# A change to a kernel

A Trainium2 kernel in raw Bass. Each change is traced through the code before it is run; then its result is given, and at the end why.

## The inputs

From the reference program:

~~~python
kernel_name = 'mk_gnn_ffn_d1_gnn_r8_0ffe34'
~~~

The reference program's inputs, by name, type and shape:

~~~text
x: float32 [6250, 256]
src: int32 [100000]
dst: int32 [100000]
L0_gnn_W: float32 [256, 256]
L0_gnn_att_src: float32 [8, 32]
L0_gnn_att_dst: float32 [8, 32]
L0_gnn_bias: float32 [256]
L0_gnn_ln_scale: float32 [256]
L0_gnn_ln_bias: float32 [256]
L0_ffn_W_gat: float32 [256, 16]
L0_ffn_att_src: float32 [4, 4]
L0_ffn_att_dst: float32 [4, 4]
L0_ffn_b_gat: float32 [16]
L0_ffn_ln_gamma: float32 [16]
L0_ffn_ln_beta: float32 [16]
L0_ffn_W1: float32 [4, 256, 512]
L0_ffn_b1: float32 [4, 512]
L0_ffn_W2: float32 [4, 512, 256]
L0_ffn_b2: float32 [4, 256]
L0_ffn_edge_index: int32 [2, 131072]
~~~

## The kernel

This version passes the check below. Parts that the changes do not touch are left out, as marked.

~~~python
import concourse.bass as bass
from concourse import mybir
from contextlib import ExitStack
N = 6250
T = 49
NP = T * 128
D = 256
BLK = 128
CH = 4
NSL = 4
CG = 8
HB = 512
HC = 560
HW = HC + 50
LAST = N - 1 - 48 * 128
ONE = 2.0 ** 124 * 1024 / 1052
SPREAD = 16.0
PRE2 = 8
LATE = 3
class Tick:
    def __init__(self, sem):
        self.sem, self.n = sem, 0
    def one(self):
        self.n += 1
        return self.sem, 1
    def now(self):
        return self.sem, self.n
class Graph:
    pass
def build(nc, x_d, src_d, dst_d, W_d, as_d, ad_d, bias_d, lns_d, lnb_d, Wg_d, gas_d, gad_d, bg_d, gam_d, bet_d,
# ... lines 31 to 33 left out
    ALU = mybir.AluOpType
    ACT = mybir.ActivationFunctionType
    X = mybir.AxisListType.X
    ctx = ExitStack()
    with ctx:
        def sb(name, shape, dt=f32):
            return ctx.enter_context(nc.sbuf_tensor(name, shape, dt))
        def pb(name, shape, dt=f32):
            return ctx.enter_context(nc.psum_tensor(name, shape, dt))
        def sem(name):
            return ctx.enter_context(nc.semaphore(name))
        def sems(names):
            return [sem(n) for n in names.split()]
        flags = sb("flags", [1, 16], i32)
        g1, g2 = Graph(), Graph()
        g1.n, g1.E, g1.J, g1.H, g1.C = 1, 100000, 782, 8, 32
        g2.n, g2.E, g2.J, g2.H, g2.C = 2, 131072, 1024, 4, 4
        for q in (g1, g2):
# ... lines 52 to 58 left out
            q.table = nc.dram_tensor(f"table{q.n}", (NP, q.P), f32).ap()
            q.asrc = nc.dram_tensor(f"asrc{q.n}", (NP, q.H), f32).ap()
            q.tm_d = nc.dram_tensor(f"tm{q.n}", (2 * q.K * 128,), i16).ap()
            q.dl = sb(f"dl{q.n}", [128, q.NCH])
            q.dl16 = sb(f"dlh{q.n}", [128, q.NCH], f16) if q.n == 2 else None
            q.tab = sb(f"tab{q.n}", [128, (T + 1) * 2 * q.H])
            q.tmf = sb(f"tmr{q.n}", [128, 2 * q.K * 128], i16)
            q.tm = q.tmf[0:1, :]
# ... lines 67 to 72 left out
        PAIRED = (NC1 - T + 1) // CG * CG
        NSUM1 = PAIRED // 2 + NC1 - PAIRED
        def sums_in(c):
            return c // 2 if c <= PAIRED else PAIRED // 2 + c - PAIRED
        SECT = [41, 42] + list(range(45, NC2 // W2, 3)) + [NC2 // W2]
        NSEC = len(SECT) - 1
        idx1f = sb("idx1", [128, 1664])
        g1.idx = idx1f[:, 0:NC1].bitcast(u32)
        g2.idx = sb("idx2", [128, NC2], u32)
        slots1 = nc.dram_tensor("slots1", (NC1 * BLK, 2), i32).ap()
        rowS_d = nc.dram_tensor("rowS", (J1, BLK), i32).ap()
        rowD_d = nc.dram_tensor("rowD", (J1, BLK), i32).ap()
        cu_d = nc.dram_tensor("cu1", (BLK, T), f32).ap()
        eu_d = nc.dram_tensor("eu1", (T, BLK), f32).ap()
        tu_d = nc.dram_tensor("tu1", (T,), f32).ap()
        Y_d = nc.dram_tensor("Y", (25, 4, 128, 2 * D), f32).ap()
        big = sb("big", [128, (T + 1) * g1.R])
        x_f = sb("x_sb", [128, T * D])
        x_sb = x_f[:, :].rearrange("p (t d) -> p t d", d=D)
        acc1 = big[:, :].rearrange("p (t r) -> p t r", r=g1.R)
        acc2f = sb("acc2", [128, (T + 1) * g2.AR])
        acc2 = acc2f[:, :].rearrange("p (t r) -> p t r", r=g2.AR)
        xT = acc1
        early = sb("early", [128, 4608])
        Wt = early[:, 0:512].rearrange("p (k d) -> p k d", k=2)
        attB = early[:, 512:1024].rearrange("p (k d) -> p k d", k=2)
        fold = early[:, 1024:1536].rearrange("p (k d) -> p k d", k=2)
        xn = early[:, 1536:2048].rearrange("p (k d) -> p k d", k=2)
        xTb = early[:, 2048:2560].rearrange("p (s k n) -> p s k n", s=2, k=2)
        hrow = [early[:, 2560:2824], early[:, 2824:3088], big[:, 12288:12552], big[:, 12552:12816]]
        Wx1 = early[:, 3088:3632].rearrange("p (k d) -> p k d", k=2)
        biasB, lnsB, lnbB = early[:, 3632:3888], early[:, 3888:4144], early[:, 4144:4400]
        Wx2 = sb("Wx2", [128, 2, 24])
        gatB = sb("gatB", [128, 2, 16])
        gB = sb("gB", [128, 3, 16])
        b2B = sb("b2B", [128, 4, D])
        b1c = sb("b1c", [128, 4, 4])
        iota = sb("iota", [128, 128])
        ident = sb("ident", [128, 128])
        ident16 = sb("ident16", [128, 128], b16)
        tri = sb("tri", [128, 128])
# ... lines 114 to 132 left out
        nb1 = sb("nb1", [128, T])
        asall = sb("asall", [128, T, 8])
        mv3, rs3, nb3 = mv1, rs1, nb1
        Gb = sb("Gb", [128, NSL, CH, g1.R])
        Sall = sb("Sall", [128, 3072])
        Sb = Sall[:, 0:2048].rearrange("p (s c n) -> p s c n", s=NSL, c=CH)
        DR = Sall[:, 2048:3072].bitcast(f16).rearrange("p (s n) -> p s n", s=2)
# ... lines 140 to 142 left out
        G1 = [z.rearrange("p (c r) -> p c r", c=CG) for z in
              [Gb[:, :, :, :].rearrange("p s c r -> p (s c r)")[:, CG * g1.R * n:CG * g1.R * (n + 1)] for n in range(2)] +
              [early[:, 1200:1200 + CG * g1.R]]]
        tab31f = early[:, 0:1200].bitcast(b16)
        tab31 = tab31f.rearrange("p (t w h) -> p t w h", w=3, h=16)
        rest31 = Sall[:, 0:800].rearrange("p (t h) -> p t h", h=16)
        adt = sb("adt", [128, CG, 16])
        dlT_d = nc.dram_tensor("dlT1", (K1 * 128, 128), f16).ap()
        bst = Sall[:, 392:392 + 6 * T].rearrange("p (t w) -> p t w", w=6)
        tab3 = g2.dl[:, 0:600].bitcast(b16).rearrange("p (t w h) -> p t w h", w=3, h=8)
        rest3 = Sall[:, 0:400].rearrange("p (t h) -> p t h", h=8)
        ad2 = big[:, T * g1.R:T * g1.R + 128].rearrange("p (c h) -> p c h", h=8)
        sums2 = [asall[:, :, :].rearrange("p t h -> p (t h)")[:, 160 * n:160 * n + 160].rearrange("p (c r) -> p c r", r=20)
                 for n in range(2)]
        zb = sb("zb", [128, NSL, CH, 8])[:, :, :, :]
        zc = sb("zc", [128, NSL, CH, 8])[:, :, :, :]
        rec1 = Sall[:, 0:392].rearrange("p (t h) -> p t h", h=8)
        me, mr, mx = (early[:, 768 * n:768 * n + 768].rearrange("p (s d) -> p s d", s=3) for n in range(3))
        mx3 = early[:, 2304:2816].rearrange("p (s d) -> p s d", s=2)
        hrow2 = early[:, 2816:3328].rearrange("p (s t r) -> p s t r", s=2, t=8)
        bias3, lnb3 = early[:, 4400:4528].bitcast(b16), early[:, 3632:3760].bitcast(b16)
        b3rest, b3part, b3row = Gb[:, 0, 0, 0:256], Gb[:, 1, 0, 0:128].bitcast(b16), Gb[:, 2, 0, 0:128].bitcast(b16)
        ones16 = sb("ones16", [128, 128], b16)
        pbank = [pb(f"pb{i}", [128, 512]) for i in range(8)]
        sbank = [pbank[2], pbank[3], pbank[4]]
        z1b, z1c = (z.rearrange("p s c h -> p (s c h)").rearrange("p (s c h) -> p s c h", s=2, c=CG) for z in (zb, zc))
        def tmp(i, dt, n=1024):
            ap = big[:, i * 1024:i * 1024 + n]
            return ap.bitcast(dt) if dt != f32 else ap
        def xtmp(i, dt, n=1024):
            ap = x_f[:, i * 1024:i * 1024 + n]
            return ap.bitcast(dt) if dt != f32 else ap
# ... lines 175 to 185 left out
        FIRST = 4
        xgroups = [(0, FIRST), (FIRST, 10), (10, 20), (20, 34), (34, T)]
        XEND = [hi - 1 for _, hi in xgroups]
        def stats_by(i):
            return min(FIRST + 2 * (i + 1), i + 20, T)
        XDONE = [min(i for i in range(T) if stats_by(i) >= hi) for _, hi in xgroups]
        NB = 8
# ... lines 193 to 206 left out
        CT = [x_f[:, 7680 + 64 * n:7744 + 64 * n].bitcast(f16) for n in range(2)]
# ... lines 208 to 219 left out
        def turn_at(k):
            return 5 * k + 2
        def column(j):
            return j // HB * HB + j % 16 * (HB // 16) + j % HB // 16
        def hot_at(g):
            return 5 * (g // 4) + g % 4 + 3
        def hot_bank(g):
            return pbank[7 if g < HB // 4 + 2 else 5]
# ... lines 228 to 236 left out
        dlT2_d = nc.dram_tensor("dlT2", (K2 * 128, 128), f16).ap()
        tab3f = g2.dl[:, 0:600].bitcast(b16)
        tabw = g2.dl[:, 600:984].bitcast(b16).rearrange("p (s n) -> p s n", s=2)
        z2 = [z.rearrange("p s c h -> p (s c h)")[:, 0:64].rearrange("p (c h) -> p c h", h=4) for z in (zb, zc)]
        hh = early[:, 0:4096].rearrange("p (s f n) -> p s f n", s=2, f=4)
        Yb = [z.rearrange("p (t d) -> p t d", t=2)
              for z in (idx1f[:, 0:512], idx1f[:, 512:1024], idx1f[:, 1024:1536])]
        NYB = len(Yb)
        groups = [(4 * i, 4) for i in range(12)] + [(48, 1)]
        blk = [(ei, gi) for ei in range(4) for gi in range(13)]
        Yr = [z.rearrange("p (e t d) -> p e t d", e=4, t=2) for z in
              [big[:, 2048 * n:2048 * n + 2048] for n in range(6)] +
              [early[:, 2048 * n:2048 * n + 2048] for n in range(2)] +
              [Gbf[:, 2048 * n:2048 * n + 2048] for n in range(2)]]
        NY = len(Yr)
# ... lines 252 to 258 left out
        def outs(n):
            return min(8 * (n + 1 - len([k for k in pe_pairs if k <= n])), 4 * (T - len(pe_tiles)))
        def wait_read(e, n):
            if n in pe_pairs:
                e.wait_ge(p_dn, len(downs) + pe_tiles.index((n, 1)) + 1)
            else:
                e.wait_ge(v_out, outs(n))
        l_e1, l_e2, l_w, l_row, l_blk, p_tm, s_map1, s_map2, p_hot = sems("l_e1 l_e2 l_w l_row l_blk p_tm s_map1 s_map2 p_hot")
        l_h = sems("l_h0 l_h1 l_h2 l_h3")
        s_c, s_v, s_stage, s_cnt, p_tot, s_pair, s_flag, s_fold = sems(
            "s_c s_v s_stage s_cnt p_tot s_pair s_flag s_fold")
        a_rs, s_mv, s_nb, a_xn, p_tr, v_xT, p_ft, a_hc, v_tw = sems("a_rs s_mv s_nb a_xn p_tr v_xT p_ft a_hc v_tw")
        l_e1d, l_wa = sems("l_e1d l_wa")
        s_pk, p_pk, s_map, p_map, s_ready, s_tab = sems("s_pk p_pk s_map p_map s_ready s_tab")
# ... lines 273 to 287 left out
        tail2 = dict(zip(names2.split(), sems(" ".join(n + "z" for n in names2.split()))))
        main2["l_g"], tail2["l_g"] = sems("l_gg0 l_gg1 l_gg2"), sems("l_gz0 l_gz1 l_gz2")
        main2["l_dr"], tail2["l_dr"] = sems("l_dq0 l_dq1"), sems("l_dz0 l_dz1")
        p_d2, a_d2, l_d2 = sems("p_d2 a_d2 l_d2")
        l_w1, l_y = sems("l_w10 l_w11"), sems("l_y0 l_y1 l_y2")
        p_up, a_gel, p_dn, v_y = sems("p_up a_gel p_dn v_y")
        s_sc, a_sc, v_out, l_o = sems("s_sc a_sc v_out l_o")
        l_yr = sems("l_yr0 l_yr1 l_yr2 l_yr3 l_yr4 l_yr5")
        l_y2 = l_yr + l_x2[0:4]
        zl = acc1[:, 0:T, 256:260]
        prod = Sall[:, 1024:1024 + 16 * T].rearrange("p (t h c) -> p t h c", t=T, c=4)
        DONE2 = SECT[0] * W2
        map1_bank = ((5, 6), (7, 4))
        def sort_order():
            yield 2000, [("keys",)]
            for b in range(T):
                yield 500, [("cmask", b)]
            for n in range(4):
                yield 3000, [("offsets", n)]
            yield 6000, [("map",)]
            yield 4000, [("tails",)]
            for w in range(2):
                yield 1500, [("row", w)]
            for b in range(T + 1):
                yield 2000, ([("pmask", b)] if b < T else []) + ([("pick", b - 1)] if b else [])
            for n in range(7):
                yield 4500, [("fields", n)]
            for n in range(9):
                yield 3300, [("codes", n)]
            yield 3000, [("lanes",)]
            for j in range(2 * HB + 8):
                ops = [("place", j - 8)] if j >= 8 else []
                if j < 2 * HB:
                    ops += [("turn", j // 16)] if j % 16 == 0 else [("hot", j // 4)] if j % 4 == 2 else []
                if 6 <= j < 2 * HB + 6:
                    ops.append(("onehots", j - 6))
                yield 400, ops
                if j == HB + 7:
                    for n in range(4):
                        yield 3000, [("decode", 0, n)]
            for n in range(4):
                yield 3000, [("decode", 1, n)]
# ... lines 330 to 339 left out
        def sort_at(n):
            return sort_slots[n] if n < len(sort_slots) else []
        def ffn_order():
            def up(bi):
                for f in range(4):
                    if groups[blk[bi][1]][1] == 4:
                        yield [("up", bi, f, 0)]
                        yield [("up", bi, f, 1)]
                    else:
                        yield [("up", bi, f, 0), ("up", bi, f, 1)]
            def down(bi):
                for j in range(groups[blk[bi][1]][1]):
                    yield [("down", bi, j)]
# ... lines 353 to 364 left out
        def ffn_at(n):
            return [op for s in ffn_steps[taken[n]:taken[n + 1]] for op in s] if n >= 0 else []
# ... lines 367 to 379 left out
        def sp_tile_map(sp, q, made, value, lt, ll):
            sp.wait_ge(made, value)
            for w in range(2):
                for k in range(q.K):
                    sp.dma_start(q.tm_d[(w * q.K + k) * 128:(w * q.K + k + 1) * 128].rearrange("(p o) -> p o", o=1),
                                 tci[:, w, k:k + 1]).then_inc(lt, 16)
            sp.wait_ge(lt, 16 * 2 * q.K)
            sp.dma_start(q.tm, q.tm_d.rearrange("(a n) -> a n", a=1)).then_inc(ll, 16)
# ... lines 388 to 406 left out
        def sp_rows2(sp, m, n, base):
            r = n - 2 * base
            if r >= 2:
                sp.wait_ge(m["v_st"], r - 1)
            sp.dma_start(DR2[:, n % 2, :], dlT2_d[8 * n:8 * n + 8, :].rearrange("c n -> (c n)").partition_broadcast(128)).then_inc(
                m["l_dr"][n % 2], 16)
# ... lines 413 to 456 left out
        def sync_program(sp):
            def edges_in(buf, ap, o, done):
                n = g1.E - 127 * J1 - o
                for lo, hi in ((0, 112), (112, 127)):
                    sp.dma_start(buf[lo:hi, :], ap[o + lo * J1:o + hi * J1].rearrange("(p j) -> p j", j=J1)).then_inc(done, 16)
                sp.dma_start(buf[127:128, 0:n], ap[o + 127 * J1:g1.E].rearrange("(p j) -> p j", p=1)).then_inc(done, 16)
# ... lines 463 to 483 left out
            for i in range(T):
                sp.wait_ge(a_hc, i + 1)
                sp.dma_start(g1.table[128 * i:128 * i + 128, :], hrow[i % 4]).then_inc(l_h[i % 4], 16)
                if i == 8:
                    sp.dma_start(Wx2[:, :, 0:16], Wg_d.rearrange("(k p) n -> p k n", p=128), **slow).then_inc(l_w, 16)
# ... lines 489 to 498 left out
            sp_true_peaks(sp, g1, 2, 1)
            sp.wait_ge(v_tw, T)
            sp.dma_start(src2, ei_d[0, :].rearrange("(p j) -> p j", j=J2)).then_inc(l_e2, 16)
            sp.dma_start(dst2, ei_d[1, :].rearrange("(p j) -> p j", j=J2)).then_inc(l_e2, 16)
# ... lines 503 to 523 left out
            for g in range(len(GE)):
                n = GE[g] - GL[g] + 1
                sp.wait_ge(a_mid, a_at[("hc", g)])
                sp.dma_start(g2.table[128 * GL[g]:128 * GE[g] + 128, :].rearrange("(t p) r -> p t r", p=128),
                             hrow2[:, g % 2, 0:n, :]).then_inc(l_h[g % 2], 16)
            sp_true_peaks(sp, g2, 3, 1 + 1)
            sp.wait_ge(l_d2, 32)
# ... lines 531 to 549 left out
            def yload(n):
                k = 1 if n == 24 else 2
                if n >= NY:
                    wait_read(sp, n - NY)
                sp.dma_start(Yr[n % NY][:, :, 0:k, :].rearrange("p e t d -> p e (t d)"),
                             Y_d[n, :, :, 0:k * D].rearrange("e p c -> p e c")).then_inc(l_y2[n % NY], 16)
# ... lines 556 to 570 left out
        def sp_true_peaks(sp, q, flagged, ready):
            reg = sp.alloc_register(f"sp_peak{q.n}")
            sp.wait_ge(s_flag, flagged)
            sp.load([reg], flags[0:1, q.n:q.n + 1])
            with sp.If_ne(reg, 0):
                sp.wait_ge(s_ready, ready)
                sp.dma_start(q.asrc.rearrange("(t p) h -> p t h", p=128), asall[:, :, 0:q.H]).then_inc(l_ta[q.n - 1], 16)
            sp.free_register(reg)
        def g_true_peaks(g, q, flagged, ready):
# ... lines 580 to 606 left out
        def pool_program(g):
# ... lines 608 to 655 left out
            for k in range(4):
                g.wait_ge(l_h[k], 16 * (13 if k == 0 else 12))
            for i in range(NG1):
                if i == 3:
# ... lines 660 to 668 left out
            for kind, n in mid_g:
# ... lines 670 to 694 left out
                if kind == "p3":
                    g.tensor_scalar(t, mv[:, o, 0], -1.0, None, ALU.mult).then_inc(*gc.one())
                    g.wait_ge(*gc.now())
                    g.tensor_tensor(nb3[:, o], t, rs[:, o], ALU.mult).then_inc(g_mid, 1)
            g.wait_ge(l_h[0], 16 * 17)
            g.wait_ge(l_h[1], 16 * 15)
            reg, rn = g.alloc_register("g_tail"), g.alloc_register("g_tailn")
            g.wait_ge(s_tails, NSEC)
# ... lines 703 to 706 left out
                g_edges2(g, tail2, SECT[0], SECT[1], SECT[0])
                for n in range(1, NSEC):
                    g.load([rn], flags[0:1, 4 + n:5 + n])
                    with g.If_ne(rn, 0):
                        g_edges2(g, tail2, SECT[n], SECT[n + 1], SECT[0])
            g.free_register(rn)
            g.free_register(reg)
        def a_features(a, q, i, m, rs, nb):
            if i < T:
                if m >= 2:
                    a.wait_ge(p_tr, m - 1)
                a.activation(xn[:, i % 2, :], x_sb[:, i, :], ACT.Identity, scale=rs[:, i:i + 1], bias=nb[:, i:i + 1]).then_inc(a_xn, 1)
            if 0 <= i - 2 < T:
                m2 = m - 2
                a.wait_ge(p_ft, m2 + 1)
                if m2 >= 4:
                    a.wait_ge(l_h[m2 % 4], 16 * (m2 // 4))
                a.copy(asall[:, m2, 0:8], pbank[2 + m2 % 2][:, 256:264])
                a.copy(hrow[m2 % 4], pbank[2 + m2 % 2][:, 0:q.R]).then_inc(a_hc, 1)
        def a_sort(a, op):
            if op[0] == "turn":
                k = op[1]
                a.wait_ge(p_hot, turn_at(k))
                a.copy(CT[k % 2], hot_bank(4 * k)[:, 0:128]).then_inc(a_av, 1)
            if op[0] == "hot":
                g = op[1]
                a.wait_ge(p_hot, hot_at(g))
                if g >= 4:
                    a.wait_ge(p_pl, 4 * (g - 3))
                a.activation(Av[g % 4], hot_bank(g)[:, :], ACT.Relu).then_inc(a_av, 1)
        def a_ffn(a, op):
            if op[0] == "up" and op[3] == 1:
                _, bi, f, _ = op
                ei, gi = blk[bi]
                n, nt, b = 4 * bi + f, groups[gi][1], 5 + (4 * bi + f) % 2
                a.wait_ge(p_up, n + 1)
                if bi >= 2:
                    a.wait_ge(p_dn, last_down[bi - 2] + 1)
                a.activation(hh[:, bi % 2, f, 0:nt * 128], pbank[b][:, 0:nt * 128], ACT.Gelu,
                             bias=b1c[:, ei, f:f + 1]).then_inc(a_gel, 1)
        def a_edges2(a, m, lo, hi, base, fill, tag):
            regs = [a.alloc_register(f"acr{tag}_{k}") for k in range(W2)]
            nf = 0
            def tables(i, u):
                r = i - base
                a.load(regs[u * CH:u * CH + CH], g2.tm[0:1, i * W2 + u * CH:i * W2 + u * CH + CH])
                if u == 0 and r >= 2:
                    a.wait_ge(m["p_ad"], 4 * (r - 2) + 4)
                for k in range(u * CH, u * CH + CH):
                    t = a.copy(tabw[:, i % 2, 24 * k:24 * k + 24],
                               tab3f[:, bass.ds(a.snap(regs[k], min_val=0, max_val=T * 24), 24)])
                t.then_inc(m["a_tw"], 1)
# ... lines 759 to 772 left out
                            nf += 1
            for r in regs:
                a.free_register(r)
        def scalar_program(a):
            a.wait_ge(s_c, 11)
            def deviations(k):
                lo, hi = xgroups[k]
                a.wait_ge(s_mv, k + 1)
                a.activation(rs1[:, lo:hi], mv1[:, lo:hi, 1], ACT.Sqrt, bias=epsc[:, :]).then_inc(a_rs, 1)
            a.activation(rs1[:, 0:1], epsc[:, :], ACT.Sqrt).then_inc(a_rs, 1)
            a.wait_ge(a_rs, 1)
            deviations(0)
            for i in range(T + 2):
                for k in range(1, len(xgroups)):
                    if i == XDONE[k] + 1:
                        deviations(k)
                for k in range(len(xgroups)):
                    if i == xgroups[k][0]:
                        a.wait_ge(s_nb, k + 1)
                a_features(a, g1, i, i, rs1, nb1)
            a.wait_ge(s_map, 5)
            a.wait_ge(l_d1, 16)
            a.wait_ge(l_h[2], 16 * 12)
            a.wait_ge(l_h[3], 16 * 12)
            for k in range(11):
                a.activation(big[:, 1200 * k:1200 * k + 1200], ones[:, 0:1].broadcast_to([128, 1200]), ACT.Copy,
                             scale=0.0).then_inc(a_rs, 1)
            for i in range(NG1 + 1):
                e = i - 1
                if i >= 1:
                    a.wait_ge(p_tp, e + 1)
                    if e >= 2:
                        a.wait_ge(p_sum, sums_in(CG * (e - 1)))
                    a.copy(S1[:, e % 2, :, :].rearrange("p c n -> p (c n)"), pbank[0][:, :].bitcast(b16)).then_inc(a_w32, 1)
                for k in range(CG):
                    if k == 3 and i >= 1:
# ... lines 809 to 812 left out
            for h, (kn, rows) in enumerate(((4, 128), (4, 128), (1, NC2 - 1024))):
                a.wait_ge(p_d2, h + 1)
                a.copy(dlT2[0:rows, 4 * h:4 * h + kn, :].rearrange("p k n -> p (k n)"),
                       pbank[5 + h][0:rows, 0:128 * kn]).then_inc(a_d2, 1)
            for kind, i in mid_a:
# ... lines 818 to 837 left out
                if kind == "xt":
                    a.wait_ge(p_mid, p_at[("tr", i)])
                    a.copy(xT[:, i, 0:256], pbank[i % 2][:, 0:256]).then_inc(a_mid, 1)
                if kind == "hc":
                    a.wait_ge(p_mid, p_at[("ft", GE[g])])
                    if g >= 2:
                        a.wait_ge(l_h[g % 2], 16 * (13 - g % 2 + g // 2))
                    a.copy(hrow2[:, g % 2, 0:GE[g] - GL[g] + 1, 0:20], mid_F(g)[:, :, 0:20]).then_inc(a_mid, 1)
            a.wait_ge(s_self, 1)
            a.activation(acc2[:, 0:T, 16:20], small4[:, :].rearrange("p (t h) -> p t h", h=4), ACT.Exp).then_inc(a_self, 1)
            a.wait_ge(s_self, 2)
            a.activation(zl, zl, ACT.Exp).then_inc(a_self, 1)
            a.wait_ge(s_start2, 1)
            a.wait_ge(l_h[0], 16 * 17)
            a.wait_ge(l_h[1], 16 * 15)
            for step in ffn_steps[0:PRE2]:
                for op in step:
# ... lines 855 to 877 left out
            for kind, q in out_a:
# ... lines 879 to 885 left out
                else:
                    a.wait_ge(p_dn, len(downs) + q + 1)
                    a.copy(x_sb[:, 2 * n + j, :], pbank[q % 2][:, 0:D]).then_inc(a_sc, 1)
        late2 = Sall
        hk = late2[:, 1472:2256].rearrange("p (t c) -> p t c", t=T)
# ... lines 891 to 898 left out
        GE = [7, 15, 23, 31, 39, 45, 48]
        LASTG = len(GE) - 1
        GL = [0] + [e + 1 for e in GE[:-1]]
        def group_of(i):
            return next(g for g, e in enumerate(GE) if i <= e)
# ... lines 904 to 958 left out
        def mid_A(i):
            return pbank[5 + i % 2][:, 0:256]
        def mid_B(i):
            return pbank[(7, 4)[i % 2]][:, 0:256]
        def mid_F(g):
            return pbank[2 + g % 2][:, 0:24 * (GE[g] - GL[g] + 1)].rearrange("p (t c) -> p t c", c=24)
        def p_features(pe, q, Wx, i, m):
            M = q.F + 2 * q.H
            if i < T:
                pe.wait_ge(a_xn, m + 1)
                if m >= 2:
                    pe.wait_ge(v_xT, m - 1)
                for k in range(2):
                    t = pe.transpose(pbank[m % 2][:, k * 128:k * 128 + 128], xn[:, i % 2, k * 128:k * 128 + 128], ident[:, :])
                t.then_inc(p_tr, 1)
            if 0 <= i - 1 < T:
                i1, m1 = i - 1, m - 1
                pe.wait_ge(v_xT, m1 + 1)
                if m1 == 0:
                    pe.wait_ge(s_fold, 1)
                if m1 >= 2:
                    pe.wait_ge(v_tw, m1 - 1)
                col = xTb[:, i1 % 2, :, :]
                for k in range(2):
                    t = pe.matmul(pbank[2 + m1 % 2][:, 0:M], col[:, k, :], Wx[:, k, :], start=k == 0, stop=k == 1)
                t.then_inc(p_ft, 1)
        def p_map_row(pe, q, made, value, banks):
            pe.wait_ge(made, value)
            for k in range(q.K):
                t = pe.matmul(pbank[banks[k // 4]][0:1, 128 * (k % 4):128 * (k % 4) + 128], tcn[:, k:k + 1], ident[:, :],
                              start=True, stop=True)
            t.then_inc(p_tm, 1)
        def p_peaks(pe, q, n):
            H = q.H
            pe.wait_ge(s_pk, 2 * n + 1)
            pe.transpose(pbank[4][0:2 * H, 0:128], small[:, 0:2 * H], ident[:, :]).then_inc(p_pk, 1)
            pe.wait_ge(s_pk, 2 * n + 2)
            pe.matmul(pbank[4][:, 128:128 + 2 * H], ones[0:2 * H, :], small[0:2 * H, 0:2 * H], start=True, stop=True).then_inc(p_pk, 1)
        def peak_views(q):
            H = q.H
            return (Sb[:, 0, 1, 0:1], Sb[:, 0, 1, 8:8 + H],
                    (x_f[:, 1024:] if q.n == 1 else early)[:, 0:q.NCH * H].rearrange("p (c h) -> p c h", h=H), Sb[:, 1, 0, :],
                    Sb[:, 2:4, :, :].rearrange("p s c n -> p (s c n)")[:, 0:H * 128].rearrange("p (h n) -> p h n", n=128))
        def p_true_peaks(pe, q, flagged, ready):
            H = q.H
# ... lines 1004 to 1018 left out
        def p_sort(pe, op):
# ... lines 1020 to 1063 left out
            if op[0] == "place":
                j = op[1]
                n, w = j % NB, j // HB
                A = Av[j // 4 % 4][:, j % 4 * 128:j % 4 * 128 + 128]
# ... lines 1068 to 1101 left out
            def lookups(n):
                i, u = divmod(n, 4)
                r = i - base
                pe.wait_ge(m["a_tw"], n - 4 * base + 1)
                pe.wait_ge(m["v_st"], 2 * r + u // 2 + 1)
                if r >= 2:
                    pe.wait_ge(m["v_z"], 4 * (r - 2) + 1)
                for k in range(u * CH, u * CH + CH):
                    t = pe.matmul(pbank[i % 2][:, 24 * k:24 * k + 24], ST2[:, k // 8, k % 8, :], tabw[:, i % 2, 24 * k:24 * k + 24],
                                  start=True, stop=True)
                t.then_inc(m["p_ad"], 1)
# ... lines 1113 to 1129 left out
                        if fill:
                            for op in ffn_at(nf):
                                p_ffn(pe, op)
                            nf += 1
        def tensor_program(pe):
            pe.wait_ge(s_c, 10)
            pe.wait_ge(s_cnt, 1)
            pe.matmul(pbank[5][0:NB1, :], astride, bF1[:, 0:512], start=True, stop=True)
            pe.matmul(pbank[6][0:NB1, 0:J1 - 512], astride, bF1[:, 512:J1], start=True, stop=True)
            pe.matmul(pbank[7][0:NB1, 0:1], below, ones[:, 0:1], start=True, stop=True).then_inc(p_tot, 1)
            pe.wait_ge(s_cnt, 2)
            pe.matmul(pbank[7][:, 64:64 + NB1], ones[0:NB1, :], junk[0:NB1, 0:NB1], start=True, stop=True).then_inc(p_tot, 1)
            for i in range(T + 1):
                p_features(pe, g1, Wx1, i, i)
                if i == 6:
                    pe.wait_ge(s_cnt, 3)
                    pe.matmul(pbank[7][:, 128:129], ones[:, :], small[:, 0:1], start=True, stop=True).then_inc(p_tot, 1)
                if i == MAP1:
                    p_map_row(pe, g1, s_pair, 1, (7, 6))
            pe.wait_ge(s_map, 1)
            for n in range(2):
                z3 = (tmp(4, f32, 896) if n == 0 else tmp(3, f32, 896)).rearrange("p (k n) -> p k n", n=128)
                for h, k0 in enumerate((0, 4)):
                    for k in range(min(4, K1 - k0)):
                        t = pe.transpose(pbank[map1_bank[n][h]][:, k * 128:k * 128 + 128], z3[:, k0 + k, :], ident[:, :])
                    t.then_inc(p_map, 1)
            p_peaks(pe, g1, 0)
            p_true_peaks(pe, g1, 2, 1)
            tab31s = tab31f.rearrange("p (t w) -> p t w", w=3)
            regs = [pe.alloc_register(f"per_{k}") for k in range(CG)]
            for i in range(NG1 + 2):
                if 1 <= i <= NG1:
                    pe.wait_ge(v_oT, i)
                    if i >= 2:
                        pe.wait_ge(a_w32, i - 1)
# ... lines 1165 to 1271 left out
        def vector_program(v):
            c = Tick(s_v)
            even, odd = junk[:, 0:T], junk[:, T:2 * T]
            def block_of(out, in_, add):
                v.tensor_scalar(nchi[:, :], in_, float(add), None, ALU.add).then_inc(*c.one())
                v.wait_ge(*c.now())
                v.tensor_scalar(nchi[:, :], nchi[:, :], 7, 1023, ALU.logical_shift_right, ALU.bitwise_and).then_inc(*c.one())
                v.wait_ge(*c.now())
                v.tensor_copy(out, nchi[:, :]).then_inc(*c.one())
                v.wait_ge(*c.now())
            def prefix(cum, n):
                v.tensor_tensor_scan(cum, ones[:, 0:T], n, 0.0, ALU.mult, ALU.add).then_inc(*c.one())
                v.wait_ge(*c.now())
            def even_odd():
                v.tensor_copy(nchi[:, :], nch[:, :]).then_inc(*c.one())
                v.wait_ge(*c.now())
                v.tensor_scalar(nchi[:, :], nchi[:, :], 2046, None, ALU.bitwise_and).then_inc(*c.one())
                v.wait_ge(*c.now())
                v.tensor_copy(even, nchi[:, :]).then_inc(*c.one())
                v.wait_ge(*c.now())
                v.tensor_tensor(odd, nch[:, :], even, ALU.subtract).then_inc(*c.one())
                prefix(thr[:, 0:T], even)
                prefix(thr[:, T:2 * T], odd)
            def from_end():
                v.tensor_scalar(thr[:, T:2 * T], thr[:, T:2 * T], -1.0, float(NC1), ALU.mult, ALU.add).then_inc(*c.one())
                v.wait_ge(*c.now())
# ... lines 1298 to 1334 left out
            def stats(j):
                if j % 12 == 0:
                    v.wait_ge(l_x2[j // 12], 16)
                v.bn_stats(bst[:, j, :], x_sb[:, j, :]).then_inc(*c.one())
            def whole_stats(j):
                v.wait_ge(*c.now())
                v.bn_aggr(mv1[:, j, :], bst[:, j, :]).then_inc(*((s_mv, 1) if j in XEND else c.one()))
# ... lines 1342 to 1365 left out
                whole_stats(j)
            v.wait_ge(l_wa, 16 * 4)
            for w in range(2):
                v.tensor_tensor(fold, Wt, attB[:, w, :].unsqueeze(1).broadcast_to([128, 2, D]), ALU.mult).then_inc(*c.one())
                v.wait_ge(*c.now())
                t = v.tensor_reduce(Wx1[:, :, D + 8 * w:D + 8 * w + 8], fold.rearrange("p k (h c) -> p k h c", c=32), X, ALU.add)
                if w == 0:
                    t.then_inc(*c.one())
                    v.wait_ge(*c.now())
                else:
                    t.then_inc(s_fold, 1)
            rstd(v, c, mv1, rs1, nb1, 0, FIRST, 2)
            for i in range(T + 2):
                now = range(stats_by(i - 1), stats_by(i))
                for j in now:
                    stats(j)
                for k in range(1, len(xgroups)):
                    if i == XDONE[k] + 1:
                        rstd(v, c, mv1, rs1, nb1, xgroups[k][0], xgroups[k][1], k + 2)
                if 0 <= i - 1 < T:
                    m1 = i - 1
                    v.wait_ge(p_tr, m1 + 1)
                    if m1 >= 2:
                        v.wait_ge(p_ft, m1 - 1)
                    v.tensor_copy(xTb[:, m1 % 2, :, :], pbank[m1 % 2][:, 0:256].rearrange("p (k n) -> p k n", k=2)).then_inc(v_xT, 1)
                if 0 <= i - 2 < T:
                    m2 = i - 2
                    v.wait_ge(a_hc, m2 + 1)
                    v.tensor_copy(g1.tab[:, 16 * m2:16 * m2 + 8], pbank[2 + m2 % 2][:, 264:272]).then_inc(v_tw, 1)
                for j in now:
                    whole_stats(j)
                if i == 2:
                    v.wait_ge(l_e1, 96)
                    v.scalar_tensor_tensor(tmp(3, f32, J1), dst1, 1.0, nxt1, ALU.mult, ALU.is_gt, accum_out=small[:, 0:1]).then_inc(s_cnt, 1)
                if i == 10:
                    v.wait_ge(p_tot, 3)
                    v.tensor_copy(flags[0:1, 0:1], pbank[7][0:1, 128:129]).then_inc(s_flag, 1)
                if i == UNS + 12:
                    v.wait_ge(l_w, 16 * 10)
                    for w in range(2):
                        v.tensor_tensor(fold[:, :, 0:16], Wx2[:, :, 0:16], gatB[:, w, :].unsqueeze(1).broadcast_to([128, 2, 16]),
# ... lines 1407 to 1420 left out
            for n in range(2):
                for h, k0 in enumerate((0, 4)):
                    cols = min(NC1 - k0 * 128, 512)
                    v.wait_ge(p_map, 2 * n + h + 1)
                    v.tensor_copy((g1.idx if n == 0 else g1.dl[:, :])[:, k0 * 128:k0 * 128 + cols],
                                  pbank[map1_bank[n][h]][:, 0:cols]).then_inc(s_map, 1)
            v.wait_ge(s_map, 5)
            v.sem_inc(s_ready, 1)
# ... lines 1429 to 1432 left out
            def add(n):
# ... lines 1434 to 1446 left out
                if n:
                    v.wait_ge(v_add, n)
                o = big[:, bass.ds(v.snap(regs[rg + k], min_val=0, max_val=T * g1.R), g1.R)]
                v.tensor_tensor(o, o, sbank[n % 3][:, 0:g1.R], ALU.add).then_inc(v_add, 1)
            def terms(e):
                v.wait_ge(p_ad, e + 1)
                if e:
                    v.wait_ge(v_z, 4 * e)
                v.tensor_reduce(adt[:, :, :], pbank[1][:, 0:CG * 48].rearrange("p (c w h) -> p c h w", w=3, h=16), X,
                                ALU.add).then_inc(v_z, 1)
            def rows(i):
                s = i % 2
                v.wait_ge(l_dr[s], 16 * (i // 2 + 1))
                if i >= 2:
                    v.wait_ge(p_tp, i - 1)
                v.tensor_scalar(ST1[:, s, :, :].rearrange("p c n -> p (c n)"), DR[:, s, :], pidx[:, 0:1], None,
                                ALU.is_equal).then_inc(v_oT, 1)
            def score(e):
                s = e % 2
                ar, zt = z1c[:, s, :, :], z1b[:, s, :, :]
                v.wait_ge(l_g[e % 3], 16 * CG * (e // 3 + 1))
                v.wait_ge(v_z, 4 * e + 1)
                v.tensor_tensor(ar, G1[e % 3][:, :, 256:264], adt[:, :, 0:8], ALU.add).then_inc(v_z, 1)
                v.wait_ge(v_z, 4 * e + 2)
                v.scalar_tensor_tensor(ar, ar, 0.2, ar, ALU.mult, ALU.max).then_inc(v_z, 1)
                v.wait_ge(v_z, 4 * e + 3)
                if e >= 2:
                    v.wait_ge(a_ex, e - 1)
                v.tensor_tensor(zt, ar, adt[:, :, 8:16], ALU.subtract).then_inc(v_z, 1)
            def messages(e, h):
                o = slice(2 * h, 2 * h + 2)
                hv = G1[e % 3][:, o, 0:256].rearrange("p c (h k) -> p c h k", k=32)
                if h == 0:
                    v.wait_ge(a_ex, e + 1)
                v.tensor_tensor(hv, hv, G1[e % 3][:, o, 256:264].unsqueeze(3).broadcast_to([128, 2, 8, 32]), ALU.mult).then_inc(v_msg, 1)
# ... lines 1482 to 1572 left out
            v.wait_ge(v_mid, len(mid_v))
            v.tensor_copy(asall[:, :, 0:4], acc2[:, 0:T, 16:20]).then_inc(*c.one())
            v.wait_ge(*c.now())
            shift_table(v, c, g2, 1)
# ... lines 1577 to 1620 left out
                    def section():
                        v_edges2(v, tail2, SECT[n], SECT[n + 1], SECT[0], False, f"z{n}")
                        v.wait_ge(tail2["v_ad"], (SECT[n + 1] - SECT[0]) * W2)
# ... lines 1624 to 1632 left out
            def bc16(ap):
                return ap.unsqueeze(1).broadcast_to([128, T, 16])
            def col(ap, n):
                return ap.unsqueeze(2).broadcast_to([128, T, n])
            def heads(ap):
                return ap.rearrange("p t (h c) -> p t h c", c=4)
# ... lines 1639 to 1650 left out
            v.wait_ge(*c.now())
            v.tensor_reduce(m1, hk, X, ALU.add).then_inc(*c.one())
            v.wait_ge(*c.now())
            v.tensor_scalar(m1, m1, 1.0 / 16, None, ALU.mult).then_inc(*c.one())
            v.wait_ge(*c.now())
            v.tensor_tensor(hk, hk, col(m1, 16), ALU.subtract).then_inc(s_sc, 1)
            v.wait_ge(s_sc, 1)
            hg = big[:, 2048 * 6:2048 * 6 + T * 16].rearrange("p (t c) -> p t c", t=T)
# ... lines 1659 to 1666 left out
            v.wait_ge(*c.now())
            v.scalar_tensor_tensor(sc4, sc4, 0.25, col(ct, 4), ALU.mult, ALU.mult).then_inc(*c.one())
            v.wait_ge(*c.now())
            v.tensor_tensor(sc4, sc4, bmean.unsqueeze(1).broadcast_to([128, T, 4]), ALU.add).then_inc(*c.one())
            v.wait_ge(*c.now())
            v.tensor_reduce(m1, sc4, X, ALU.max).then_inc(*c.one())
            v.wait_ge(*c.now())
            v.tensor_tensor(r1, sc4, col(m1, 4), ALU.subtract).then_inc(s_sc, 1)
            for n in range(3):
                v.tensor_tensor(over[n], sc4[:, :, 0:3 - n], sc4[:, :, n + 1:4], ALU.is_ge).then_inc(*c.one())
# ... lines 1677 to 1688 left out
            v.wait_ge(*c.now())
            v.tensor_tensor(gate, r1, col(ct, 4), ALU.mult).then_inc(s_sc, 1)
            v.wait_ge(s_sc, 4)
            done = 0
# ... lines 1693 to 1704 left out
        def v_map_row(v, q, made, value, banks, w):
            v.wait_ge(p_tm, value)
            for n, bank in enumerate(banks):
                m = min(512, 128 * q.K - 512 * n)
                o = w * 128 * q.K + 512 * n
                v.tensor_scalar(q.tmf[0:1, o:o + m], pbank[bank][0:1, 0:m], float(2 * q.H if w else q.AR), None,
                                ALU.mult).then_inc(made, 1)
# ... lines 1712 to 1787 left out
        def rstd(v, c, mv, rs, nb, lo, hi, n):
            v.wait_ge(a_rs, n)
            v.reciprocal(rs[:, lo:hi], rs[:, lo:hi]).then_inc(*c.one())
            v.wait_ge(*c.now())
            v.scalar_tensor_tensor(nb[:, lo:hi], mv[:, lo:hi, 0], -1.0, rs[:, lo:hi], ALU.mult, ALU.mult).then_inc(s_nb, 1)
# ... lines 1793 to 1849 left out
        def shift_table(v, c, q, n):
            H = q.H
            tabv = q.tab[:, 0:T * 2 * H].rearrange("p (t w) -> p t w", t=T)
            v.wait_ge(*c.now())
            v.tensor_reduce(small[:, 0:H], asall[:, :, 0:H].rearrange("p t h -> p h t"), X, ALU.max).then_inc(*c.one())
            v.tensor_reduce(small[:, H:2 * H], asall[:, :, 0:H].rearrange("p t h -> p h t"), X, ALU.min).then_inc(*c.one())
            v.wait_ge(*c.now())
            v.tensor_scalar(small[:, H:2 * H], small[:, H:2 * H], -1.0, None, ALU.mult).then_inc(s_pk, 1)
# ... lines 1858 to 1869 left out
            v.tensor_copy(tabv[:, :, H:2 * H], q.peak[:, 0:H].unsqueeze(1).broadcast_to([128, T, H])).then_inc(*c.one())
            v.memset(q.tab[:, T * 2 * H:(T + 1) * 2 * H], 0.0).then_inc(*c.one())
            v.wait_ge(*c.now())
        def finish_shift(v, c, q):
            H = q.H
# ... lines 1875 to 1892 left out
        def v_true_peaks(v, q, own):
            H = q.H
# ... lines 1895 to 1901 left out
            with v.If_ne(reg, 0):
# ... lines 1903 to 1905 left out
                if own:
# ... lines 1907 to 1914 left out
                    v.wait_ge(xs["m"], 4)
                    v.tensor_tensor(tabv[:, :, H:2 * H], zl, asall[:, :, 0:H], ALU.max).then_inc(xs["m"], 1)
                    v.wait_ge(xs["m"], 5)
                else:
                    v.memset(q.tab[:, :].rearrange("p (t w) -> p t w", w=2 * H)[:, :, H:2 * H], -1e30).then_inc(xs["m"], 1)
                    v.wait_ge(xs["m"], 1)
                v.sem_clear(xs["m"])
# ... lines 1922 to 1947 left out
        def v_sort(v, c, op, tile_counts):
            ident2 = ident[:, 0:T]
            if op[0] == "keys":
                v.wait_ge(v_tw, T)
                v.memset(Z16, 0.0).then_inc(*c.one())
                v.tensor_copy(tri16, tri[:, :]).then_inc(*c.one())
# ... lines 1954 to 2137 left out
            if op[0] == "decode":
                w, step = op[1], op[2]
                R, E, M, L, A, Q = (t.bitcast(i32) for t in dcd)
# ... lines 2141 to 2198 left out
        def v_ffn(v, op):
            if op[0] == "down":
                _, bi, j = op
                ei = blk[bi][0]
                n = downs[(bi, j)]
                sl = slot_of[n] % NYB
                v.wait_ge(p_dn, n + 1)
                if slot_of[n] >= NYB:
                    v.wait_ge(l_y[sl], 16 * (slot_of[n] // NYB))
                v.tensor_tensor(Yb[sl][:, j % 2, :], pbank[(4, 7)[n % 2]][:, 0:D], b2B[:, ei, :], ALU.add).then_inc(v_y, 1)
        def v_edges2(v, m, lo, hi, base, fill, tag):
            regs = [v.alloc_register(f"dvr{tag}_{k}") for k in range(8)]
            nf = 0
            def onehot(n):
                i, u = divmod(n, 4)
                r = n - 4 * base
                if r >= 8:
                    v.wait_ge(m["p_sm"], (r - 8) * CH + CH)
                v.tensor_tensor(S2[:, i % 2, u * CH:u * CH + CH, :], iota16[:, 0:128].unsqueeze(1).broadcast_to([128, CH, 128]),
                                g2.dl16[:, n * CH:n * CH + CH].unsqueeze(2).broadcast_to([128, CH, 128]),
                                ALU.is_equal).then_inc(m["v_oh"], 1)
            def rows(i, h):
                r = 2 * (i - base) + h
                v.wait_ge(m["l_dr"][h], 16 * (i - base + 1))
                if r >= 2:
                    v.wait_ge(m["p_ad"], 2 * (r - 2) + 2)
                v.tensor_scalar(ST2[:, h, :, :].rearrange("p c n -> p (c n)"), DR2[:, h, :], pidx[:, 0:1], None,
                                ALU.is_equal).then_inc(m["v_st"], 1)
# ... lines 2227 to 2239 left out
            def messages(i):
                r, G = i - base, Gt2[i % 3]
                hv = G[:, :, 0:16].rearrange("p c (h k) -> p c h k", k=4)
                G = G[:, :, 0:20]
# ... lines 2244 to 2258 left out
            def whole(n):
                v.wait_ge(m["p_sm"], 8 * (n - 2 * base) + 8)
                v.tensor_reduce(sums2[n % 2], pbank[2 + n % 2][:, 0:480].rearrange("p (c w r) -> p c r w", w=3, r=20), X,
                                ALU.add).then_inc(m["v_wh"], 1)
            def add(c):
                rc = c - base * W2
                rg = 4 * (c // CH % 2)
                if c % CH == 0:
                    v.load(regs[rg:rg + 4], g2.tm[0:1, c:c + CH])
                if rc % 8 == 0:
                    v.wait_ge(m["v_wh"], rc // 8 + 1)
                if rc:
                    v.wait_ge(m["v_ad"], rc)
                o = acc2f[:, bass.ds(v.snap(regs[rg + c % CH], min_val=0, max_val=T * g2.AR), 20)]
                v.tensor_tensor(o, o, sums2[c // 8 % 2][:, c % 8, :], ALU.add).then_inc(m["v_ad"], 1)
# ... lines 2274 to 2305 left out
        def _(e):
            sync_program(e)
        @block.scalar
        def _(e):
            scalar_program(e)
        @block.vector
        def _(e):
            vector_program(e)
        @block.tensor
        def _(e):
            tensor_program(e)
        @block.gpsimd
        def _(e):
            pool_program(e)
_INS = ['x', 'src', 'dst', 'L0_gnn_W', 'L0_gnn_att_src', 'L0_gnn_att_dst', 'L0_gnn_bias', 'L0_gnn_ln_scale',
        'L0_gnn_ln_bias', 'L0_ffn_W_gat', 'L0_ffn_att_src', 'L0_ffn_att_dst', 'L0_ffn_b_gat', 'L0_ffn_ln_gamma',
        'L0_ffn_ln_beta', 'L0_ffn_W1', 'L0_ffn_b1', 'L0_ffn_W2', 'L0_ffn_b2', 'L0_ffn_edge_index']
def kernel(**inputs):
# ... lines 2324 to 2329 left out
    for name in _INS:
        a = _np.ascontiguousarray(inputs[name])
        arrays[f"in_{name}_dram"] = a
        args.append(nc.dram_tensor(f"in_{name}_dram", a.shape, _mybir.dt.from_np(a.dtype), kind="ExternalInput").ap())
    args.append(nc.dram_tensor("out_0_dram", (N, D), _mybir.dt.float32, kind="ExternalOutput").ap())
# ... lines 2335 to 2338 left out
~~~

## The check

Each version is built for the chip and then run in the instruction-level simulator with its race detector on. The run must end, and the outputs must be finite and agree with the reference within bounds. A version can fail by a data race, a semaphore race, a deadlock, NaN or inf, wrong values, a read of memory that it has not written, or a refusal by the build. The simulator fills memory that was never written with NaN and refuses most reads of bytes that still belong to an earlier tile.

## Change 1, to the kernel above

~~~diff
--- before.py
+++ after.py
@@ -98,7 +98,7 @@
         attB = early[:, 512:1024].rearrange("p (k d) -> p k d", k=2)
         fold = early[:, 1024:1536].rearrange("p (k d) -> p k d", k=2)
         xn = early[:, 1536:2048].rearrange("p (k d) -> p k d", k=2)
-        xTb = early[:, 2048:2560].rearrange("p (s k n) -> p s k n", s=2, k=2)
+        xTb = [z.rearrange("p (k n) -> p k n", k=2) for z in (early[:, 2048:2304], early[:, 2304:2560], big[:, 9984:10240])]
         hrow = [early[:, 2560:2824], early[:, 2824:3088], big[:, 12288:12552], big[:, 12552:12816]]
         Wx1 = early[:, 3088:3632].rearrange("p (k d) -> p k d", k=2)
         biasB, lnsB, lnbB = early[:, 3632:3888], early[:, 3888:4144], early[:, 4144:4400]
@@ -716,13 +716,13 @@
                 if m >= 2:
                     a.wait_ge(p_tr, m - 1)
                 a.activation(xn[:, i % 2, :], x_sb[:, i, :], ACT.Identity, scale=rs[:, i:i + 1], bias=nb[:, i:i + 1]).then_inc(a_xn, 1)
-            if 0 <= i - 2 < T:
-                m2 = m - 2
-                a.wait_ge(p_ft, m2 + 1)
-                if m2 >= 4:
-                    a.wait_ge(l_h[m2 % 4], 16 * (m2 // 4))
-                a.copy(asall[:, m2, 0:8], pbank[2 + m2 % 2][:, 256:264])
-                a.copy(hrow[m2 % 4], pbank[2 + m2 % 2][:, 0:q.R]).then_inc(a_hc, 1)
+            if 0 <= i - 3 < T:
+                m3 = m - 3
+                a.wait_ge(p_ft, m3 + 1)
+                if m3 >= 4:
+                    a.wait_ge(l_h[m3 % 4], 16 * (m3 // 4))
+                a.copy(asall[:, m3, 0:8], pbank[2 + m3 % 3][:, 256:264])
+                a.copy(hrow[m3 % 4], pbank[2 + m3 % 3][:, 0:q.R]).then_inc(a_hc, 1)
         def a_sort(a, op):
             if op[0] == "turn":
                 k = op[1]
@@ -782,7 +782,7 @@
             a.activation(rs1[:, 0:1], epsc[:, :], ACT.Sqrt).then_inc(a_rs, 1)
             a.wait_ge(a_rs, 1)
             deviations(0)
-            for i in range(T + 2):
+            for i in range(T + 3):
                 for k in range(1, len(xgroups)):
                     if i == XDONE[k] + 1:
                         deviations(k)
@@ -971,16 +971,16 @@
                 for k in range(2):
                     t = pe.transpose(pbank[m % 2][:, k * 128:k * 128 + 128], xn[:, i % 2, k * 128:k * 128 + 128], ident[:, :])
                 t.then_inc(p_tr, 1)
-            if 0 <= i - 1 < T:
-                i1, m1 = i - 1, m - 1
-                pe.wait_ge(v_xT, m1 + 1)
-                if m1 == 0:
+            if 0 <= i - 2 < T:
+                m2 = m - 2
+                pe.wait_ge(v_xT, m2 + 1)
+                if m2 == 0:
                     pe.wait_ge(s_fold, 1)
-                if m1 >= 2:
-                    pe.wait_ge(v_tw, m1 - 1)
-                col = xTb[:, i1 % 2, :, :]
+                if m2 >= 3:
+                    pe.wait_ge(v_tw, m2 - 2)
+                    pe.wait_ge(a_hc, m2 - 2)
                 for k in range(2):
-                    t = pe.matmul(pbank[2 + m1 % 2][:, 0:M], col[:, k, :], Wx[:, k, :], start=k == 0, stop=k == 1)
+                    t = pe.matmul(pbank[2 + m2 % 3][:, 0:M], xTb[m2 % 3][:, k, :], Wx[:, k, :], start=k == 0, stop=k == 1)
                 t.then_inc(p_ft, 1)
         def p_map_row(pe, q, made, value, banks):
             pe.wait_ge(made, value)
@@ -1139,7 +1139,7 @@
             pe.matmul(pbank[7][0:NB1, 0:1], below, ones[:, 0:1], start=True, stop=True).then_inc(p_tot, 1)
             pe.wait_ge(s_cnt, 2)
             pe.matmul(pbank[7][:, 64:64 + NB1], ones[0:NB1, :], junk[0:NB1, 0:NB1], start=True, stop=True).then_inc(p_tot, 1)
-            for i in range(T + 1):
+            for i in range(T + 2):
                 p_features(pe, g1, Wx1, i, i)
                 if i == 6:
                     pe.wait_ge(s_cnt, 3)
@@ -1375,7 +1375,7 @@
                 else:
                     t.then_inc(s_fold, 1)
             rstd(v, c, mv1, rs1, nb1, 0, FIRST, 2)
-            for i in range(T + 2):
+            for i in range(T + 4):
                 now = range(stats_by(i - 1), stats_by(i))
                 for j in now:
                     stats(j)
@@ -1385,13 +1385,13 @@
                 if 0 <= i - 1 < T:
                     m1 = i - 1
                     v.wait_ge(p_tr, m1 + 1)
-                    if m1 >= 2:
-                        v.wait_ge(p_ft, m1 - 1)
-                    v.tensor_copy(xTb[:, m1 % 2, :, :], pbank[m1 % 2][:, 0:256].rearrange("p (k n) -> p k n", k=2)).then_inc(v_xT, 1)
-                if 0 <= i - 2 < T:
-                    m2 = i - 2
-                    v.wait_ge(a_hc, m2 + 1)
-                    v.tensor_copy(g1.tab[:, 16 * m2:16 * m2 + 8], pbank[2 + m2 % 2][:, 264:272]).then_inc(v_tw, 1)
+                    if m1 >= 3:
+                        v.wait_ge(p_ft, m1 - 2)
+                    v.tensor_copy(xTb[m1 % 3], pbank[m1 % 2][:, 0:256].rearrange("p (k n) -> p k n", k=2)).then_inc(v_xT, 1)
+                if 0 <= i - 4 < T:
+                    m4 = i - 4
+                    v.wait_ge(p_ft, m4 + 1)
+                    v.tensor_copy(g1.tab[:, 16 * m4:16 * m4 + 8], pbank[2 + m4 % 3][:, 264:272]).then_inc(v_tw, 1)
                 for j in now:
                     whole_stats(j)
                 if i == 2:
~~~

### Trace

1. The hunks, in order.
 - `xTb` becomes three [128, 2, 128] views: `early[:, 2048:2304]`, `early[:, 2304:2560]` and, new, `big[:, 9984:10240]`.
 - `a_features` copies tile i-3, not i-2, from bank `2 + m3 % 3`, into `asall` and `hrow`, and increments `a_hc`.
 - `scalar_program` loops to T+3.
 - `p_features` multiplies tile i-2 into bank `2 + m2 % 3`, waits `v_xT`, `v_tw`, and newly `a_hc`.
 - `tensor_program` loops to T+2.
 - `vector_program` loops to T+4.
 - The vector copy into `xTb` waits `p_ft >= m1 - 2`. The copy into `g1.tab` takes tile i-4 and waits `p_ft >= m4 + 1`, where it used to wait `a_hc >= m2 + 1`.

2. Loop ends. ACT has i = 3..51 for m3 = 0..48. PE has i = 2..50 for m2 = 0..48. DVE has i = 4..52 for m4 = 0..48. All 49 tiles are handled. `stats_by(52)` is min(110, 72, 49) = 49, so the extra trips give empty `now` ranges. These ends close.

3. The `xTb` slots. The third view lies inside `big`, which holds 50 * 264 = 13200 columns (R = 264, from `hrow`'s width), and below `hrow`'s 12288. DVE writes slot m%3 before PE reads it, through `v_xT >= m2 + 1`. For reuse, tile 3 overwrites slot 0 after `p_ft >= 1`, tile 20 after `p_ft >= 18`, tile 48 after `p_ft >= 46` (tile 45 done). That closes among the feature lines. `tmp(9, ...)` would span big 9216:10240, and the printed uses are only `tmp(3)` and `tmp(4)`. Other uses stand in left-out lines, so nothing is claimed about them.

4. Can PE overwrite a feature bank early? Tile 3 goes to bank 2, used by tile 0. It waits `v_tw >= 1` and `a_hc >= 1`. Tile 20 (bank 4) waits 18 and 18, so tile 17 has been read by both engines. Tile 48 waits 46 and 46. This reuse closes. The transposes use banks 0 and 1 and wait `v_xT >= m - 1`, unchanged.

5. Deadlock? Trip i = 20: ACT sets `xn` 20, then waits `p_ft >= 18` for tile 17. PE at trip 19 gives that, needing `v_xT` 18, `v_tw` 16 and `a_hc` 16. DVE reaches `v_tw` 16 at its trip 19 (m4 = 15), which needs `p_ft` 16, produced at PE trip 17, and before it `p_tr >= 19`, from PE trip 18. ACT reached `a_hc` 16 at trip 18, after `p_ft` 16. No engine waits for something later than itself. At the start, `m2 >= 3` spares the first tiles. At the statistics, DVE trip 8 waits in `rstd` for `a_rs`, which ACT gives at trip 8 before its features (XDONE is 7 for the group ending at 20), and ACT trip 7 needs only `p_ft` 5. No cycle is found.

6. What did the removed `v.wait_ge(a_hc, m2 + 1)` order? First, the bank. ACT reads `pbank[2 + m3 % 3][:, 256:264]` and `[:, 0:q.R]`; DVE reads `[:, 264:272]` of the same bank. Both now need only `p_ft >= m + 1`. Is there an indirect order? For m = 17, DVE at trip 21 also waits `p_tr >= 21`, meaning PE transposed tile 20. That needs `a_xn >= 21`, which ACT raises at trip 20 in the activation before the copies of tile 17. PE had by then passed trip 19, whose `a_hc` wait is 15. `p_ft >= 18` brings the same wait and, through trip 19's `a_xn >= 20`, at most `a_hc` 16. So `a_hc >= 18` is not implied: DVE may read bank 4 while ACT reads it.

7. Does it matter that both are reads and the columns differ? The Trainium skill's page on PSUM says that two different engines on one bank and quadrant collide, ACT read with DVE read included, even at disjoint columns. A two-engine access to the same bank in all four quadrants is therefore a conflict. The one-trip lag of DVE makes an overlap less likely in time, but no semaphore excludes it.

8. Second, what else rested on that wait? ACT writes `asall[:, m3, 0:8]`, followed by the `hrow` copy that increments `a_hc`. DVE reads it in `shift_table`: `v.tensor_reduce(small[:, 0:H], asall[:, :, 0:H]...`, over all 49 tiles. Before the change DVE had passed `a_hc >= 49` in its loop. Now, after trip 52, DVE knows `p_ft >= 49`, and through PE's tile 48 wait only `a_hc >= 46`.

9. Could a later wait restore it? The printed waits after the loop are on `p_map` and `s_map`. PE's `p_map` transposes follow `s_map >= 1` with no `a_hc` wait after tile 48. `shift_table` starts with `v.wait_ge(*c.now())`, which is DVE's own counter. The graph 1 call of it is not printed, and lines 1407 to 1420 and 1429 to 1432 are left out, so a wait there is not excluded. On the printed lines, tiles 46 to 48 of `asall` are written by ACT and read by DVE unordered.

10. Bank 4 is also newly in the features; tile 47 uses it (47 % 3 = 2). The `map1_bank` transposes into banks 7 and 4 follow `s_map >= 1`, and the printed PE lines no longer imply `a_hc >= 48`. The producer of that first `s_map` is left out, so this one stays open. The index `p_map_row(..., (7, 6))` does not touch bank 4.

11. The operands of the new copies are legal: fp32 PSUM reads by ACT and DVE, fp32 SBUF operands for PE, and M = 272 columns within one 512-column bank. The build has no printed reason to refuse, and the new `xTb` is a list indexed as one.

12. Weighing. The rotation of banks and slots holds and there is no deadlock. The dropped `a_hc` wait leaves the ACT and DVE reads of the same feature bank unordered from tile 0 on, and leaves the final `asall` reads unordered with ACT's writes. The bank conflict is met first. Values would probably be right in most schedules, so a race report is expected rather than wrong values. Forecast: a data race.

Verdict before the run: it fails with a data race (chance of passing: 10 in 100).

### Result

The version failed with a data race.

~~~text
PsumBankConflict: PSUM bank conflict (core 0): DVE READ(pb2) and the earlier Activation READ(pb2) both use PSUM bank 2, partitions 0-31, and nothing orders them: the earlier instruction is Activation instruction #9 and engine DVE is only synchronized with Activation instructions through #7.
Prior Instruction I-1143 : ACT TensorCopy out=[dt.float32@early_set+2560:[[4608, 128], [1, 264]]] in=[dt.float32@pb2_set:[[512, 128], [1, 264]]]  update:S[a_hc]++1
Current Instruction I-12816 : DVE TensorCopy wait:S[p_ft]>=1 out=[dt.float32@tab1_set:[[800, 128], [1, 8]]] in=[dt.float32@pb2_set+264:[[512, 128], [1, 8]]]  update:S[v_tw]++1
~~~

## Trying a fix

Step 6 found this fault. Tile 0 in `pb2` is read by Activation #9 at columns 0:264 into `hrow` and by DVE at 264:272 into `tab1`; DVE has only `p_ft>=1` and knows Activation through #7. DVE needs `a_hc >= m4 + 1`, also for step 8's `asall`. Step 10's bank 4 handover needs `v_tw >= T` on PE.

~~~diff
--- before.py
+++ after.py
@@ -1148,4 +1148,5 @@
                     p_map_row(pe, g1, s_pair, 1, (7, 6))
             pe.wait_ge(s_map, 1)
+            pe.wait_ge(v_tw, T)
             for n in range(2):
                 z3 = (tmp(4, f32, 896) if n == 0 else tmp(3, f32, 896)).rearrange("p (k n) -> p k n", n=128)
@@ -1391,5 +1392,5 @@
                 if 0 <= i - 4 < T:
                     m4 = i - 4
-                    v.wait_ge(p_ft, m4 + 1)
+                    v.wait_ge(a_hc, m4 + 1)
                     v.tensor_copy(g1.tab[:, 16 * m4:16 * m4 + 8], pbank[2 + m4 % 3][:, 264:272]).then_inc(v_tw, 1)
                 for j in now:
~~~

ACT raises `a_hc` for tile i-4 at its trip i-1, after `p_ft` for that tile, so DVE trip i waits for nothing later than itself and both reads follow PE. The last trip restores `a_hc >= 49` before `asall` is reduced. PE's extra wait needs only DVE's loop, whose printed lines need no `p_map`. The main remaining risk is another use of `big[:, 9984:10240]` in left-out lines; passing is still more likely. Chance of passing: 77 in 100.

The patched version passed the check.

The run confirms the order of the two bank reads; the patched version was not run on a chip. The patch cures the fault but orders more than needed. "needs `v_tw >= T` on PE" is false: tile 47 is bank 4's last, so 48 is enough, and only before the second index's transposes. That hunk guesses at a left-out `s_map` producer and was not tested alone. DVE can no longer read a tile's bank while ACT copies that tile; it can still run beside ACT's copies of later tiles, which are in other banks. PE's `a_hc` wait is now redundant.

## Why change 1 failed

The deciding rule is on the Trainium skill's PSUM page: two engines on one bank and quadrant conflict, two reads at disjoint columns included. Before the change `v.wait_ge(a_hc, m2 + 1)` put ACT's copies before DVE's read. On a chip an actual overlap raises `PSUM_COLLISION` and mostly returns wrong data; whether these two copies overlap in time was not run.

The trace in hindsight. The forecast was right. Step 6 decided it, with step 7 supplying the read-read rule.

Step 5 is false in "`v_tw` 16 and `a_hc` 16": tile 17 waits `m2 - 2` = 15 on each, as step 6 has it for `a_hc`. Its "needs only `p_ft` 5" leaves out that ACT trip 7 (m3 = 4) also waits `p_tr` >= 6 and `l_h[0]` >= 16. Step 10 is false in "no longer imply `a_hc >= 48`": before the change the last such PE wait was `v_tw` >= 47, which gave `a_hc` 47.

The second fault, step 8's `asall` tiles 46 to 48, rests partly on left-out lines, as step 9 says, and the results do not settle it. The patched version lacks it, since m4 = 48 waits `a_hc` >= 49. Whether step 10's bank 4 handover was open in the failing version is not settled either; the patched version closes it with PE's `v_tw` wait. Step 12's "probably be right" is a guess.

To carry over. When a change replaces a consumer's wait on another reader by a wait on the producer, check whether that reader shares the PSUM bank: on trn2 an ACT read and a DVE read of one bank and quadrant need an order even at disjoint columns.
